# A change to a kernel

A Trainium2 kernel in raw Bass. Each change is traced through the code before it is run; then its result is given, and at the end why.

## The inputs

The reference program's inputs, by name, type and shape:

~~~text
x: float32 [2048, 256]
adj: float32 [2048, 2048]
L0_gnn_weight: float32 [256, 256]
L2_gnn_Wq: float32 [256, 256]
L2_gnn_bq: float32 [256]
L2_gnn_Wk: float32 [256, 256]
L2_gnn_bk: float32 [256]
L2_gnn_Wv: float32 [256, 256]
L2_gnn_bv: float32 [256]
L3_gnn_Wks: float32 [8, 256, 64]
L3_gnn_Wqs: float32 [8, 256, 64]
L3_gnn_Wvs: float32 [8, 256, 64]
L3_gnn_Wo: float32 [8, 64, 256]
~~~

## The kernel

This version passes the check below. Parts that the changes do not touch are left out, as marked.

~~~python
import concourse.bass as bass
from concourse import mybir
from contextlib import ExitStack
F32 = mybir.dt.float32
F32R = mybir.dt.float32r
I32 = mybir.dt.int32
ALU = mybir.AluOpType
ACT = mybir.ActivationFunctionType
AX = mybir.AxisListType
P = 128
N = 2048
D = 256
TILES = N // P
DC = D // P
# ... lines 15 to 17 left out
HELD = 12
REST = TILES - HELD
XT_PARTS = ((0, 2), (2, 4), (4, 8), (8, 12), (12, 16))
NORM_GROUPS = ((0, 4), (4, 8), (8, 12), (12, 14), (14, 16))
# ... lines 22 to 33 left out
def active(t, lag, count=TILES):
    return not isinstance(t, int) or lag <= t < count + lag
def wait(eng, sem, value):
    if not isinstance(value, int) or value > 0:
        eng.wait_ge(sem, value)
# ... lines 39 to 53 left out
def f32(ap):
    return ap.bitcast(F32)
def build(nc, x, xT, adj, adjT, adj_diag, w0, wqT, bq, wkT, bk, wvT, bv, hwk, hwq, hwv, hwvT, hwo, hwo_rows,
          ident_in, out):
    with ExitStack() as ctx:
        def sb(name, shape, dt=F32):
            return ctx.enter_context(nc.sbuf_tensor(name, shape, dt))
# ... lines 61 to 63 left out
        with nc.sbuf_tensor("XT_low", [P, N], F32) as heads, \
                nc.sbuf_tensor("wv_hi", [P, DC, D + 2], F32R) as wv_hi, \
                nc.sbuf_tensor("wv_lo", [P, DC, D + 2], F32R) as wv_lo:
            pass
        XT = sb("XT", [P, DC, N])
        opA_hi = sb("opA_hi", [P, TILES, D], F32R)
        opA_lo = sb("opA_lo", [P, TILES, D], F32R)
        X2 = sb("X2", [P, TILES, D])
        incidences = sb("incidences", [P, 2, N])
        m_hi = sb("m_hi", [P, DC, D], F32R)
        m_lo = sb("m_lo", [P, DC, D], F32R)
        keyT_hi = sb("keyT_hi", [P, DC, N], F32R)
        keyT_lo = sb("keyT_lo", [P, DC, N], F32R)
        with nc.sbuf_tensor("column_pairs", [P, 2, HELD, 2, P], F32) as column_pairs:
            pass
        raw = sb("raw", [P, 2, N])
# ... lines 80 to 85 stand in the diff
        wvT_sb = sb("wvT_sb", [P, DC, D])
        bq_sb = sb("bq_sb", [P, DC])
        bk_sb = sb("bk_sb", [P, DC])
        bv_sb = sb("bv_sb", [P, D])
        wvo_sb = sb("wvo_sb", [P, DC, D])
        ident = sb("ident", [P, P])
        ones = sb("ones", [P, P])
        deg_count = sb("deg_count", [P, 2, TILES])
        deg, count = deg_count[:, 0, :], deg_count[:, 1, :]
        with nc.sbuf_tensor("sign_out", [P, N], mybir.dt.bfloat16) as sign_out:
            pass
# ... lines 97 to 120 left out
        flag_int = sb("flag_int", [1, 1], I32)
        ysum = sb("ysum", [P, 2, D])
        xn = sb("xn", [P, 2, D])
        stats = sb("stats", [P, 2, 6])
        mv = sb("mv", [P, 2, 2])
        veps = sb("veps", [P, 2, 1])
        rstd = sb("rstd", [P, 2, 1])
        stats0 = sb("stats0", [P, TILES, 6])
        mv0 = sb("mv0", [P, TILES, 2])
        veps0 = sb("veps0", [P, TILES])
        rstd0 = sb("rstd0", [P, TILES])
# ... lines 132 to 137 stand in the diff
        nmax = sb("nmax", [P, 2, 1])
        wsum = sb("wsum", [P, 2, 1])
        rsum = sb("rsum", [P, 1])
        y3 = vf
        diag_rc = qf
        stats3 = sb("stats3", [P, 6])
        mv3 = sb("mv3", [P, 2])
        veps3 = sb("veps3", [P, 1])
        rstd3 = sb("rstd3", [P, 1])
        out_tile = sb("out_tile", [P, 2, D])
        wq_rows, wk_rows = out_tile, xT_tile[:, :, :, :].rearrange("p a c q -> p a (c q)")
        psum = ctx.enter_context(nc.psum_tensor("psum", [P, 8, BLK], F32))
        wide = psum[:, 0:CHUNKS, :]
        bank = [psum[:, CHUNKS + i, :] for i in range(4)]
# ... lines 152 to 160 left out
        branch = [ysum[:, 0, :], ysum[:, 1, :], xn[:, 0, :], xn[:, 1, :]]
# ... lines 162 to 169 left out
        wq_rows_out, wk_rows_out = (wide[:, k, :].rearrange("p (k d) -> p k d", k=DC) for k in (2, 3))
# ... lines 171 to 174 left out
        xT_out2 = bank[3][:, D:2 * D].rearrange("p (c q) -> p c q", c=DC)
        attended = bank[2][:, 0:D]
        mixed = bank[2][:, D:2 * D]
# ... lines 178 to 183 left out
        row_summed, row_counted = sem("row_summed"), sem("row_counted")
        ident_added, col_hi, col_lo, col_used = (sem(n) for n in ("ident_added", "col_hi", "col_lo", "col_used"))
        first_hi, first_lo = sem("first_hi"), sem("first_lo")
        rest_ident, rest_hi, rest_lo = (sem(n) for n in ("rest_ident", "rest_hi", "rest_lo"))
        dve_held, pe_held = sem("dve_held"), sem("pe_held")
        consts = sem("consts")
        xw_done, wvo_ps, wvo_ready = sem("xw_done"), sem("wvo_ps"), sem("wvo_ready")
        norms_done, degree_step, flag_step = sem("norms_done"), sem("degree_step"), sem("flag_step")
        deg1_done, dinv_done, rcount_done = sem("deg1_done"), sem("dinv_done"), sem("rcount_done")
        z_hi, z_lo, totals_done = sem("z_hi"), sem("z_lo"), sem("totals_done")
# ... lines 194 to 204 stand in the diff
                        "added stats mv veps rstd normed stored0 stored1 zeroed")
        head_wq, head_wk, head_wv = (stage[:, 0, k * DC * KD:(k + 1) * DC * KD].rearrange("p (c k) -> p c k", c=DC)
                                     for k in range(3))
        head_wo = stage[0:KD, 1, 0:D]
        head_key_hi, head_key_lo = keyT_hi[0:KD, 0, :], keyT_lo[0:KD, 0, :]
        head_value_hi, head_value_lo = opA_hi[:, :, 0:KD], opA_lo[:, :, 0:KD]
        head_qf, head_q_hi, head_q_lo = qf[0:KD, 0, :], q_hi[0:KD, 0, 0:P], q_lo[0:KD, 0, 0:P]
        head_key_out = wide[0:KD, :, :]
        head_value_out = [bank[2 + k][:, :].rearrange("p (t k) -> p t k", t=TILES // 2) for k in range(2)]
        head_q_out = bank[3][0:KD, 0:P]
# ... lines 215 to 237 left out
        def score_order(u):
            return (0, 2, 1, 3) if isinstance(u, int) and u == 0 else range(CHUNKS)
        def mixed_out(u):
            return mixed_late.get(u, mixed) if isinstance(u, int) else mixed
        def next_pair(t, s):
            return t + 1 if s == 1 and active(t, 1, TILES - 2) else None
# ... lines 244 to 247 left out
        def _(sp):
            def rows(j):
                wait(sp, row_summed, j - 3)
                wait(sp, row_counted, j - 3)
# ... lines 252 to 254 left out
            def column_pair(p):
                wait(sp, col_lo, 2 * (p - 1))
# ... lines 257 to 259 left out
            def transposed_rows(k):
                cols = slice(XT_PARTS[k][0] * P, XT_PARTS[k][1] * P)
                sp.dma_start(XT[:, :, cols], xT[:, :, cols]).then_inc(xT_in[k], 16)
# ... lines 263 to 269 left out
            rows(0)
            first_columns(0)
            sp.wait_ge(row_in[0], 16)
            rows(1)
            first_columns(1)
            transposed_rows(1)
            for p in range(1, TILES // 2):
                rows(2 * p)
                column_pair(p)
                rows(2 * p + 1)
# ... lines 280 to 292 left out
            def blocks1(t, s):
                if isinstance(t, int) and t < 2:
                    sp.wait_ge(col_lo, TILES)
                wait(sp, L1["inc"], (t - 1) * 2)
                wait(sp, L1["signs"], t - 1)
                sp.dma_start(raw[:, s, :], adjT[tile_cols(t), :]).then_inc(L1[f"in{s}"], 16)
            over_tiles(sp, blocks1)
            def attention(t, s):
                if active(t, 4):
# ... lines 302 to 304 left out
                if active(t, 0):
                    if isinstance(t, int) and t < 2:
                        sp.wait_ge(L1["inc"], (TILES - 1 + t) * 2)
                        sp.wait_ge(L1["signs"], TILES - 1 + t)
                    wait(sp, L2["tr_ps"], (t - 1) * CHUNKS)
# ... lines 310 to 332 left out
        def _(pool):
# ... lines 334 to 358 left out
            def norm_scale(L, t, s):
                pool.wait_ge(L["mv"], t + 1)
                nc.gpsimd.tensor_tensor(veps[:, s, :], mv[:, s, 1:2], ln_eps, ALU.add).then_inc(L["veps"], 1)
                pool.wait_ge(L["veps"], t + 1)
                nc.gpsimd.tensor_tensor(rstd[:, s, :], veps[:, s, :], minus_half[:, 0:1], ALU.pow)\
                    .then_inc(L["rstd"], 1)
            def keep_rows(L, t, s):
                pool.wait_ge(L["xn"], t + 1)
                if L is L1:
                    nc.gpsimd.tensor_tensor(X2[:, t, :], xn[:, s, :], bv_sb[:, :], ALU.add).then_inc(L["rows"], 1)
                else:
                    nc.gpsimd.tensor_copy(X[:, t, :], xn[:, s, :]).then_inc(L["rows"], 1)
            def group_scale(g):
                lo, hi = NORM_GROUPS[g]
                part = slice(lo, hi)
                mean, var = (mv0[:, part, k:k + 1].rearrange("p t o -> p (t o)") for k in range(2))
                pool.wait_ge(L0["mv"], hi)
# ... lines 376 to 391 left out
            def step1(t, s):
                if active(t, 0):
# ... lines 394 to 396 left out
            over_tiles(pool, step1)
            def step2(t, s):
                if active(t, 0):
                    norm_scale(L2, t, s)
                    keep_rows(L2, t, s)
                if active(t, 1):
                    u = t - 1
                    pool.wait_ge(L2["mv3"], u + 1)
                    nc.gpsimd.tensor_tensor(veps3[:, :], mv3[:, 1:2], ln_eps, ALU.add)\
                        .then_inc(L2["veps3"], 1)
                    pool.wait_ge(L2["veps3"], u + 1)
# ... lines 408 to 414 stand in the diff
                with pool.Fori(0, TILES) as t:
                    pool.wait_ge(G["mv"], t + 1)
                    nc.gpsimd.tensor_tensor(veps3[:, :], mv3[:, 1:2], ln_eps, ALU.add).then_inc(G["veps"], 1)
                    pool.wait_ge(G["veps"], t + 1)
                    nc.gpsimd.tensor_tensor(rstd3[:, :], veps3[:, :], minus_half[:, 0:1], ALU.pow)\
                        .then_inc(G["rstd"], 1)
        @block.scalar
        def _(act):
            act.dma_start(ident[:, :], ident_in).then_inc(ident_in_sem, 16)
            act.dma_start(w0_sb[:, :, :], w0).then_inc(w0_in, 16)
            act.dma_start(XT[:, :, 0:XT_PARTS[0][1] * P], xT[:, :, 0:XT_PARTS[0][1] * P]).then_inc(xT_in[0], 16)
            act.wait_ge(consts, 5)
            nc.scalar.activation(below_one[:, :], ones[:, 0:1], ACT.Copy, scale=-(1.0 - 2.0 ** -24)).then_inc(consts, 1)
            act.wait_ge(consts, 6)
            def degree(j):
                act.wait_ge(row_in[j % 4], loaded(j, j % 4, 4))
                wait(act, row_summed, j)
                nc.scalar.activation(sign_out[:, :], row_slot[j % 4], ACT.Copy,
                                     accum_out=deg[:, j:j + 1]).then_inc(row_summed, 1)
            def columns_hi(j):
# ... lines 435 to 437 left out
                wait(act, col_used, j - 1)
                nc.scalar.activation(split_block(keyT_hi, j), column_block(j), ACT.Copy).then_inc(col_hi, 1)
            def first_columns_hi(half):
# ... lines 441 to 444 left out
                nc.scalar.activation(split_block(keyT_hi, 0)[:, tiles, :], column_block(0)[:, tiles, :], ACT.Copy)\
                    .then_inc(first_hi if half == 0 else col_hi, 1)
            def operand_hi(j):
                act.wait_ge(dinv_done, j + 1)
                act.wait_ge(xw_done, j + 1)
                nc.scalar.activation(opA_hi[:, j, :], xw_out[j % 2], ACT.Copy, scale=dinv[:, j:j + 1]).then_inc(z_hi, 1)
            def rest_split_hi(r):
# ... lines 452 to 456 left out
                nc.scalar.activation(whole_hi[r], row_slot[r], ACT.Copy).then_inc(rest_hi, 1)
            def head_diagonal(t, s):
                wait(act, L1["rc_ps"], t - 1)
                nc.scalar.activation(diag_rc[:, s, :], ident[:, :], ACT.Copy, scale=rcount[:, bass.ds(t, 1)])\
# ... lines 461 to 471 left out
            def weight_norms():
                act.wait_ge(L1["signs"], TILES - 1)
                act.wait_ge(stage_qk_in, 32)
                for s in range(2):
                    wait(act, norms_done, s)
# ... lines 477 to 479 left out
            def relu(u):
                act.wait_ge(L0["acc"], u // 2 * 2 + 2 if u < HELD else u + 1)
                wait(act, L0["y"], u - 3)
                nc.scalar.activation(branch[u % 4], acc0[u], ACT.Relu, scale=dinv[:, u:u + 1]).then_inc(L0["relu"], 1)
            def norm_group(g):
                act.wait_ge(L0["scale"], 4 * g + 4)
                for u in range(*NORM_GROUPS[g]):
                    nc.scalar.activation(X[:, u, :], X[:, u, :], ACT.Identity, bias=shift0[:, u:u + 1],
                                         scale=rstd0[:, u:u + 1]).then_inc(L0["xn"], 1)
            rest_split_hi(0)
            rest_split_hi(1)
            for u in range(6):
                relu(u)
            rest_split_hi(2)
            relu(6)
            relu(7)
            norm_group(0)
            relu(8)
            rest_split_hi(3)
# ... lines 499 to 505 stand in the diff
                head_diagonal(k, k)
            relu(HELD)
            relu(HELD + 1)
            norm_group(2)
            act.wait_ge(F["m_ps"], 1)
            nc.scalar.activation(fold_columns[:, 0:7], fold_columns_out[:, 0:7], ACT.Copy).then_inc(F["columns"], 1)
            relu(HELD + 2)
            norm_group(3)
            relu(HELD + 3)
            norm_group(4)
            act.wait_ge(w_in, 16 * len(later_weights))
            def fold_hi():
                act.wait_ge(F["columns"], 1)
                nc.scalar.activation(m_hi[:, :, :], m_out, ACT.Copy, scale=ATT_SCALE / 2).then_inc(F["hi"], 1)
                nc.scalar.activation(wv_hi[:, :, 0:D], wvT_sb[:, :, :], ACT.Copy).then_inc(F["hi"], 1)
                nc.scalar.activation(wv_hi[:, :, D:D + 2], fold_columns[:, 0:4].rearrange("p (c k) -> p c k", c=DC),
                                     ACT.Copy).then_inc(F["hi"], 1)
                nc.scalar.activation(q_bias[:, :], fold_columns[:, 4:6], ACT.Copy, scale=ATT_SCALE / 2)\
                    .then_inc(F["columns"], 1)
                nc.scalar.activation(row_bias[:, :], fold_columns[:, 6:7], ACT.Copy).then_inc(F["columns"], 1)
            fold_hi()
            def queries_hi(t, o, q_ps):
                act.wait_ge(L2["q_ps"], t + o + 1)
                wait(act, L2["scores"], t * CHUNKS)
                nc.scalar.activation(q_hi[:, o, :], q_ps, ACT.Identity, bias=q_bias[:, o:o + 1])\
                    .then_inc(L2["q_hi"], 1)
            def step1(t, s):
                for q in range(CHUNKS):
                    if q == 1 and isinstance(t, int) and t == TILES + 1:
                        for o in range(DC):
                            queries_hi(0, o, q_first[o])
                    if q == 1 and active(t, 0):
                        act.wait_ge(L1[f"in{s}"], loaded(t, s))
                        wait(act, L1["signs"], t)
                        nc.scalar.activation(sign_out[:, :], raw[:, s, :], ACT.Sign, bias=below_one[:, :],
                                             accum_out=signs[:, bass.ds(t, 1)]).then_inc(L1["signs"], 1)
                    if q == 1 and active(t, 0, TILES - 2):
                        head_diagonal(t + 2, s)
                    if q == 2 and active(t, 3):
                        w = t - 3
                        act.wait_ge(L1["value_ps"], w + 1)
                        nc.scalar.activation(opA_hi[:, w, :], value_out[:, 0:D], ACT.Copy).then_inc(L1["value_hi"], 1)
                        nc.scalar.activation(row_part[:, bass.ds(w, 1)], value_out[:, D:D + 1], ACT.Identity,
                                             bias=row_bias[:, :]).then_inc(L1["row_part"], 1)
                    if q == 3 and active(t, 2):
                        v = t - 2
                        act.wait_ge(L1["xT_ps"], v + 1)
                        wait(act, L1["value_ps"], v - 1)
                        nc.scalar.activation(keyT_hi[:, :, tile_cols(v)], xT_out1, ACT.Copy).then_inc(L1["key_hi"], 1)
                if isinstance(t, int) and t == 3:
                    act.wait_ge(wvo_ps, DC)
                    for c in range(DC):
                        nc.scalar.activation(wvo_sb[:, c, :], wvo_out[c], ACT.Copy).then_inc(wvo_ready, 1)
                    act.wait_ge(wvo_ready, DC)
                    for k, src in ((0, hwq), (1, hwk)):
# ... lines 561 to 566 stand in the diff
                wait(act, L2["attended"], (u - 1) * CHUNKS + q + 1)
                nc.scalar.activation(part_hi[:, q, :], bank[q % 2][:, :], ACT.Copy).then_inc(L2["w_hi"], 1)
            def step2(t, s):
                pair = next_pair(t, s)
                last = isinstance(t, int) and t == TILES
                if active(t, 1):
                    for q in range(CHUNKS if last else CHUNKS - 1):
                        weights_hi(t - 1, q)
                if active(t, 2):
                    u = t - 2
# ... lines 577 to 582 stand in the diff
                if pair is not None:
                    queries_hi(pair, 0, q_out)
                if active(t, 0):
                    act.wait_ge(L2["nmax"], t + 1)
                    wait(act, L2["rsum"], t - 1)
                    nc.scalar.activation(raw[:, s, :], raw[:, s, :], ACT.Exp, bias=nmax[:, s, :],
                                         accum_out=wsum[:, s, :]).then_inc(L2["exp"], 1)
                if pair is not None:
                    queries_hi(pair, 1, q_out)
            over_tiles(act, step2, lag=2, peel=4, tail=2)
            with act.If(needed(act)):
                def head_operands(h):
                    act.wait_ge(G["key_ps"], h + 1)
                    nc.scalar.activation(head_key_hi, head_key_out, ACT.Copy).then_inc(G["key_hi"], 1)
                    act.wait_ge(G["value_ps"], h + 1)
                    for k in range(2):
                        nc.scalar.activation(head_value_hi[:, k * TILES // 2:(k + 1) * TILES // 2, :],
                                             head_value_out[k], ACT.Copy).then_inc(G["value_hi"], 1)
                def tile(n, t):
                    act.wait_ge(G["qf"], n + 1)
                    nc.scalar.activation(head_q_hi, head_qf, ACT.Copy).then_inc(G["q_hi"], 1)
# ... lines 604 to 606 left out
                    for q in range(CHUNKS):
                        act.wait_ge(G["tr_ps"], n * CHUNKS + q + 1)
                        nc.scalar.activation(part_hi[:, q, :], bank[q % 2][:, :], ACT.Copy).then_inc(G["w_hi"], 1)
                    act.wait_ge(G["head_t_ps"], n + 1)
                    nc.scalar.activation(head_T, head_T_out, ACT.Copy).then_inc(G["head_t"], 1)
                heads_and_tiles(act, head_operands, tile)
        @block.vector
        def _(dve):
            def degree(j):
                dve.wait_ge(row_in[j % 4], loaded(j, j % 4, 4))
                wait(dve, row_counted, j)
                nc.vector.tensor_scalar(part_lo[:, :, :].rearrange("p q n -> p (q n)"), row_slot[j % 4], 0.0, 0.0,
                                        ALU.is_gt, ALU.add, accum_out=count[:, j:j + 1]).then_inc(row_counted, 1)
            def columns_lo(j):
                dve.wait_ge(col_hi, j + 1)
                nc.vector.tensor_tensor(split_block(keyT_lo, j), column_block(j), f32(split_block(keyT_hi, j)),
                                        ALU.subtract).then_inc(col_lo, 1)
            def first_columns_lo(half):
                dve.wait_ge(first_hi if half == 0 else col_hi, 1)
                tiles = slice(half * HELD // 2, (half + 1) * HELD // 2)
                nc.vector.tensor_tensor(split_block(keyT_lo, 0)[:, tiles, :], column_block(0)[:, tiles, :],
                                        f32(split_block(keyT_hi, 0)[:, tiles, :]), ALU.subtract)\
                    .then_inc(first_lo if half == 0 else col_lo, 1)
            def operand_lo(j):
                dve.wait_ge(z_hi, j + 1)
                nc.vector.scalar_tensor_tensor(opA_lo[:, j, :], xw_out[j % 2], dinv[:, j:j + 1], f32(opA_hi[:, j, :]),
                                               ALU.mult, ALU.subtract).then_inc(z_lo, 1)
# ... lines 634 to 637 left out
            def rest_split_lo(r):
# ... lines 639 to 641 left out
                nc.vector.tensor_tensor(whole_lo[r], row_slot[r], f32(whole_hi[r]), ALU.subtract).then_inc(rest_lo, 1)
# ... lines 643 to 655 left out
            def statistics(L, u, b):
                dve.wait_ge(L["y"], u + 1)
                nc.vector.bn_stats(stats[:, b, :], ysum[:, b, :]).then_inc(L["stats"], 1)
                dve.wait_ge(L["stats"], u + 1)
                wait(dve, L["rstd"], u - 1)
                own_instruction(dve, dve_held)
                nc.vector.bn_aggr(mv[:, b, :], stats[:, b, :]).then_inc(L["mv"], 1)
            def norm(L, u, b):
                dve.wait_ge(L["rstd"], u + 1)
                wait(dve, L["rows"], u - 1)
                nc.vector.tensor_scalar(xn[:, b, :], ysum[:, b, :], mv[:, b, 0:1], rstd[:, b, :],
                                        ALU.subtract, ALU.mult).then_inc(L["xn"], 1)
# ... lines 668 to 686 left out
            def sum_and_statistics(u):
# ... lines 688 to 692 left out
                nc.vector.bn_stats(stats0[:, u, :], X[:, u, :]).then_inc(L0["stats"], 1)
                dve.wait_ge(L0["stats"], u + 1)
                nc.vector.bn_aggr(mv0[:, u, :], stats0[:, u, :]).then_inc(L0["mv"], 1)
            rest_add_ident(1)
            rest_split_lo(0)
            rest_split_lo(1)
            for u in range(4):
                sum_and_statistics(u)
            rest_add_ident(2)
            for u in range(4, 6):
                sum_and_statistics(u)
            rest_add_ident(3)
            rest_split_lo(2)
# ... lines 706 to 712 stand in the diff
            incidence_degrees()
            for u in range(HELD, HELD + 2):
                sum_and_statistics(u)
            incidence(0, 0, 0)
            sum_and_statistics(HELD + 2)
            incidence(0, 0, 1)
            sum_and_statistics(HELD + 3)
            dve.wait_ge(w_in, 16 * len(later_weights))
            def full_edges():
                dve.wait_ge(L1["signs"], TILES)
# ... lines 723 to 730 left out
                nc.vector.tensor_tensor(signs[:, :], signs[:, :], diag_sign[:, :], ALU.subtract).then_inc(flag_step, 1)
# ... lines 732 to 742 left out
            def queries_lo(t, o, q_ps):
                dve.wait_ge(L2["q_hi"], t + o + 1)
                nc.vector.scalar_tensor_tensor(q_lo[:, o, :], q_ps, q_bias[:, o:o + 1], f32(q_hi[:, o, :]),
                                               ALU.add, ALU.subtract).then_inc(L2["q_lo"], 1)
            def values_fold_lo():
                dve.wait_ge(F["hi"], 3)
                dve.wait_ge(F["columns"], 3)
                nc.vector.tensor_tensor(wv_lo[:, :, 0:D], wvT_sb[:, :, :], f32(wv_hi[:, :, 0:D]), ALU.subtract)\
                    .then_inc(F["lo"], 1)
                nc.vector.tensor_tensor(wv_lo[:, :, D:D + 2], fold_columns[:, 0:4].rearrange("p (c k) -> p c k", c=DC),
                                        f32(wv_hi[:, :, D:D + 2]), ALU.subtract).then_inc(F["lo"], 1)
            def queries_fold_lo():
                nc.vector.scalar_tensor_tensor(m_lo[:, :, :], m_out, ATT_SCALE / 2, f32(m_hi[:, :, :]),
                                               ALU.mult, ALU.subtract).then_inc(F["lo"], 1)
            def step1(t, s):
                if isinstance(t, int) and t == 2:
                    values_fold_lo()
                if isinstance(t, int) and t == TILES + 1:
                    dve.wait_ge(L2["q_hi"], DC)
# ... lines 762 to 767 stand in the diff
                        mask_scores(0, 0, n, chunk)
                if active(t, 0) and not (isinstance(t, int) and t == 0):
                    incidence(t, s, 0)
                if active(t, 2):
                    wait(dve, L1["xT_ps"], t - 3)
                    norm(L1, t - 2, s)
                if active(t, 0) and not (isinstance(t, int) and t == 0):
                    incidence(t, s, 1)
                if isinstance(t, int) and t == 3:
                    queries_fold_lo()
                if active(t, 2):
                    v = t - 2
                    dve.wait_ge(L1["key_hi"], v + 1)
                    nc.vector.tensor_tensor(keyT_lo[:, :, tile_cols(v)], xT_out1, f32(keyT_hi[:, :, tile_cols(v)]),
                                            ALU.subtract).then_inc(L1["key_lo"], 1)
                if active(t, 3):
# ... lines 784 to 786 left out
                    nc.vector.tensor_tensor(opA_lo[:, w, :], value_out[:, 0:D], f32(opA_hi[:, w, :]), ALU.subtract)\
                        .then_inc(L1["value_lo"], 1)
                if active(t, 1):
# ... lines 790 to 804 left out
                dve.wait_ge(flag_step, 9)
                nc.vector.tensor_tensor(flag_int[0:1, :], flag[0:1, 0:1], flag[0:1, 5:6], ALU.add)\
                    .then_inc(flag_step, 1)
            def weights_lo(u, q):
                dve.wait_ge(L2["w_hi"], u * CHUNKS + q + 1)
                nc.vector.tensor_tensor(part_lo[:, q, :], bank[q % 2][:, :], f32(part_hi[:, q, :]),
                                        ALU.subtract).then_inc(L2["w_lo"], 1)
            def layer2_sum(u, b):
                dve.wait_ge(L2["attended"], (u + 1) * CHUNKS)
                dve.wait_ge(L2["exp"], u + 1)
                nc.vector.reciprocal(rsum[:, :], wsum[:, b, :]).then_inc(L2["rsum"], 1)
# ... lines 816 to 821 stand in the diff
                nc.vector.tensor_tensor(y3[:, :], mixed_out(u), xn[:, b, :], ALU.add).then_inc(L2["y3"], 1)
                dve.wait_ge(L2["y3"], u + 1)
                nc.vector.bn_stats(stats3[:, :], y3[:, :]).then_inc(L2["stats3"], 1)
                dve.wait_ge(L2["stats3"], u + 1)
                own_instruction(dve, dve_held)
                nc.vector.bn_aggr(mv3[:, :], stats3[:, :]).then_inc(L2["mv3"], 1)
            def layer3_norm(u, b):
                dve.wait_ge(L2["rstd3"], u + 1)
                wait(dve, L2[f"stored{b}"], (u - b) * 8)
                nc.vector.tensor_scalar(out_tile[:, b, :], y3[:, :], mv3[:, 0:1], rstd3[:, :],
                                        ALU.subtract, ALU.mult).then_inc(L2["out"], 1)
            def row_shift(u, b):
                dve.wait_ge(L2["masked"], (u + 1) * CHUNKS)
                wait(dve, L2["exp"], u - 1)
# ... lines 836 to 838 left out
                nc.vector.scalar_tensor_tensor(nmax[:, b, :], part, nmax[:, b, :], part,
                                               ALU.subtract, ALU.subtract).then_inc(L2["nmax"], 1)
            def step2(t, s):
                pair = next_pair(t, s)
                if isinstance(t, int) and t == 0:
                    mask_scores(0, 0, CHUNKS - 1, CHUNKS - 1)
                    row_shift(0, 0)
                    return
                if isinstance(t, int) and t == 1:
                    needs_general_path()
                if isinstance(t, int) and t == TILES:
                    weights_lo(t - 1, 0)
                    layer3_sum(t - 3, 1 - s)
                    weights_lo(t - 1, 1)
                    layer2_sum(t - 2, s)
                    statistics(L2, t - 2, s)
                    weights_lo(t - 1, 2)
                    norm(L2, t - 2, s)
                    weights_lo(t - 1, 3)
                    layer3_norm(t - 3, 1 - s)
                    return
                if isinstance(t, int) and t == TILES + 1:
                    layer3_sum(t - 3, 1 - s)
                    layer2_sum(t - 2, s)
                    statistics(L2, t - 2, s)
                    norm(L2, t - 2, s)
                    layer3_norm(t - 3, 1 - s)
                    return
                if active(t, 2):
                    layer2_sum(t - 2, s)
                    statistics(L2, t - 2, s)
                if active(t, 1):
                    weights_lo(t - 1, 0)
                if active(t, 2):
                    norm(L2, t - 2, s)
                if active(t, 3):
                    layer3_sum(t - 3, 1 - s)
                if active(t, 1):
                    weights_lo(t - 1, 1)
                if active(t, 0):
                    dve.wait_ge(L2[f"in{s}"], loaded(t, s))
                    wait(dve, L2["mx"], t)
                    mask_scores(t, s, 0, 0)
                    mask_scores(t, s, 1, 1)
                if active(t, 3):
                    layer3_norm(t - 3, 1 - s)
                if active(t, 1):
# ... lines 886 to 891 stand in the diff
                    mask_scores(t, s, 3, 3)
                    row_shift(t, s)
                if pair is not None:
                    for o in range(DC):
                        queries_lo(pair, o, q_out)
            over_tiles(dve, step2, lag=3, peel=4, tail=2)
            with dve.If(needed(dve)):
                dve.wait_ge(L2["out"], TILES)
                dve.wait_ge(L2["xT_all"], TILES)
                dve.wait_ge(L2["stored0"], 16 * TILES // 2)
                dve.wait_ge(L2["stored1"], 16 * TILES // 2)
# ... lines 903 to 907 left out
                def head_operands(h):
                    dve.wait_ge(G["key_hi"], h + 1)
                    nc.vector.tensor_tensor(head_key_lo, head_key_out.rearrange("p q n -> p (q n)"), f32(head_key_hi),
                                            ALU.subtract).then_inc(G["key_lo"], 1)
                    dve.wait_ge(G["value_hi"], h * 2 + 2)
                    for k in range(2):
                        part = slice(k * TILES // 2, (k + 1) * TILES // 2)
                        nc.vector.tensor_tensor(head_value_lo[:, part, :], head_value_out[k],
                                                f32(head_value_hi[:, part, :]), ALU.subtract)\
                            .then_inc(G["value_lo"], 1)
                def tile(n, t):
# ... lines 919 to 921 left out
                    nc.vector.tensor_tensor(head_q_lo, head_qf, f32(head_q_hi), ALU.subtract).then_inc(G["q_lo"], 1)
# ... lines 923 to 940 left out
                    for q in range(CHUNKS):
                        dve.wait_ge(G["w_hi"], n * CHUNKS + q + 1)
                        nc.vector.tensor_tensor(part_lo[:, q, :], bank[q % 2][:, :], f32(part_hi[:, q, :]),
                                                ALU.subtract).then_inc(G["w_lo"], 1)
                    dve.wait_ge(G["exp"], n + 1)
                    nc.vector.reciprocal(rsum[:, :], wsum[:, 0, :]).then_inc(G["rsum"], 1)
                    dve.wait_ge(G["attended"], n + 1)
                    dve.wait_ge(G["rsum"], n + 1)
                    nc.vector.tensor_scalar(head_padded[:, 0:KD], head_attended, rsum[:, :], None, ALU.mult)\
                        .then_inc(G["head"], 1)
                    dve.wait_ge(G["mixed"], n + 1)
# ... lines 952 to 956 left out
                with dve.Fori(0, TILES // 2) as pair:
                    for s in range(2):
                        t = pair * 2 + s
                        nc.vector.bn_stats(stats3[:, :], X[:, t, :]).then_inc(G["stats"], 1)
                        dve.wait_ge(G["stats"], t + 1)
                        own_instruction(dve, dve_held)
                        nc.vector.bn_aggr(mv3[:, :], stats3[:, :]).then_inc(G["mv"], 1)
                        dve.wait_ge(G["rstd"], t + 1)
                        dve.wait_ge(G[f"stored{s}"], pair * 16 + 16)
                        nc.vector.tensor_scalar(out_tile[:, s, :], X[:, t, :], mv3[:, 0:1], rstd3[:, :],
                                                ALU.subtract, ALU.mult).then_inc(G["normed"], 1)
        @block.tensor
        def _(pe):
            def transformed(v):
                wait(pe, z_lo, v - 1)
# ... lines 972 to 1006 left out
            def rest_sum(r):
# ... lines 1008 to 1011 left out
                for j in range(TILES):
                    hi, lo = (whole[r][:, j * P:(j + 1) * P] for whole in (whole_hi, whole_lo))
                    nc.tensor.matmul(acc, hi, opA_hi[:, j, :], start=j == 0, stop=False)
                    nc.tensor.matmul(acc, hi, opA_lo[:, j, :], start=False, stop=False)
                    last = nc.tensor.matmul(acc, lo, opA_hi[:, j, :], start=False, stop=j == TILES - 1)
                last.then_inc(L0["acc"], 1)
            def head_columns(t, s):
                pe.wait_ge(L1["rc_diag"], t + 1)
                wait(pe, L1["heads"], (t - 1) * 2)
# ... lines 1021 to 1026 left out
                    j = q * SUB + k
                    last = nc.tensor.matmul(acc_weighted[s], inc[s][:, j * P:(j + 1) * P], X[:, j, :],
                                            start=j == 0, stop=j == TILES - 1)
                if q == CHUNKS - 1:
                    last.then_inc(L1["acc"], 1)
            def fold_rows():
                pe.wait_ge(w_in, 16 * len(later_weights))
                for rows_out, wT in ((wq_rows_out, wqT_sb), (wk_rows_out, wkT_sb)):
                    for k in range(DC):
                        for c in range(DC):
                            last = nc.tensor.transpose(rows_out[:, k, c * P:(c + 1) * P], wT[:, c, k * P:(k + 1) * P],
# ... lines 1038 to 1045 stand in the diff
                        nc.tensor.matmul(m_out[:, c, :], wq_rows[:, k, cols], wk_rows[:, k, :],
                                         start=k == 0, stop=k == DC - 1)
                    for k in range(DC):
                        nc.tensor.matmul(fold_columns_out[:, 2 * c:2 * c + 2], wq_rows[:, k, cols],
                                         bk_sb[:, k:k + 1].broadcast_to([P, 2]), start=k == 0, stop=k == DC - 1)
                    for k in range(DC):
                        nc.tensor.matmul(fold_columns_out[:, 4 + c:5 + c], wk_rows[:, k, cols], bq_sb[:, k:k + 1],
                                         start=k == 0, stop=k == DC - 1)
                for k in range(DC):
                    last = nc.tensor.matmul(fold_columns_out[:, 6:7], bq_sb[:, k:k + 1].broadcast_to([P, P]),
                                            bk_sb[:, k:k + 1], start=k == 0, stop=k == DC - 1)
                last.then_inc(F["m_ps"], 1)
# ... lines 1058 to 1067 left out
            def queries(t, o, q_ps):
                wait(pe, L2["q_lo"], t + o)
# ... lines 1070 to 1084 left out
            def values(v):
                pe.wait_ge(L1["key_lo"], v + 1)
                wait(pe, L1["value_lo"], v)
                if isinstance(v, int) and v == 0:
                    pe.wait_ge(F["lo"], 2)
                for c in range(DC):
                    hi, lo = (key[:, c, tile_cols(v)] for key in (keyT_hi, keyT_lo))
                    nc.tensor.matmul(value_out, hi, wv_hi[:, c, :], start=c == 0, stop=False)
                    nc.tensor.matmul(value_out, hi, wv_lo[:, c, :], start=False, stop=False)
                    last = nc.tensor.matmul(value_out, lo, wv_hi[:, c, :],
                                            start=False, stop=c == DC - 1)
                last.then_inc(L1["value_ps"], 1)
            def step1(t, s):
                if isinstance(t, int) and t == TILES + 1:
# ... lines 1099 to 1103 left out
                for q in range(CHUNKS):
                    if q == 1 and isinstance(t, int) and t == TILES:
                        pe.wait_ge(L1["key_lo"], 2)
                        pe.wait_ge(F["lo"], 3)
# ... lines 1108 to 1117 left out
                    if q == 1 and isinstance(t, int) and t == TILES + 1:
                        pe.wait_ge(L1["y"], TILES)
                        scores(0, 0, 1)
                    if active(t, 0):
                        if q == 0:
                            if isinstance(t, int) and t < 2:
                                pe.wait_ge(L0["relu"], TILES - 1 + t)
                            wait(pe, L1["y"], t - 1)
                        if isinstance(t, int) and t == 0:
                            pe.wait_ge(L0["xn"], (q + 1) * SUB)
                        incidence_sum(t, s, q)
                        if q == CHUNKS - 1 and active(t, 0, TILES - 2):
                            head_columns(t + 2, s)
                    if q == 0 and active(t, 2):
                        values(t - 2)
                    if q == 0 and isinstance(t, int) and t == 2:
# ... lines 1134 to 1140 left out
                    if q == 2 and active(t, 1):
                        v = t - 1
                        if isinstance(t, int) and t == 1:
                            pe.wait_ge(F["columns"], 1)
                        pe.wait_ge(L1["xn"], v + 1)
                        wait(pe, L1["key_lo"], v)
                        for c in range(DC):
                            last = nc.tensor.transpose(xT_out1[:, c, :], xn[:, 1 - s, c * P:(c + 1) * P], ident[:, :])
                        last.then_inc(L1["xT_ps"], 1)
# ... lines 1150 to 1153 left out
            def transpose_weights(v, b, q):
                if q == 0:
                    pe.wait_ge(L2["exp"], v + 1)
                wait(pe, L2["w_lo"], v * CHUNKS + q - 1)
# ... lines 1158 to 1162 left out
            def attend(v, q):
                if q == 0:
                    wait(pe, L2["y"], v)
                    wait(pe, L2["y3"], v - 1)
                pe.wait_ge(L2["w_lo"], v * CHUNKS + q + 1)
                for k in range(SUB):
                    j = q * SUB + k
                    hi, lo = (part[:, q, k * P:(k + 1) * P] for part in (part_hi, part_lo))
                    nc.tensor.matmul(attended, hi, opA_hi[:, j, :], start=j == 0, stop=False)
                    nc.tensor.matmul(attended, hi, opA_lo[:, j, :], start=False, stop=False)
                    last = nc.tensor.matmul(attended, lo, opA_hi[:, j, :], start=False, stop=j == TILES - 1)
# ... lines 1174 to 1194 stand in the diff
                scores(t, s, q)
            def last_attends():
                v, b = TILES - 1, (TILES - 1) % 2
                transpose_weights(v, b, 2)
                attend(v, 0)
                transpose_weights(v, b, 3)
                attend(v, 1)
                transpose_rows(v - 1, 1 - b, TILES)
                attend(v, 2)
                mix(v - 1, 1 - b)
                attend(v, 3)
            def step2(t, s):
                if isinstance(t, int) and t == 0:
                    return
                if isinstance(t, int) and t == TILES:
                    last_attends()
                    return
                next_ready = isinstance(t, int) and t == TILES - 1
                pair = next_pair(t, s)
                scored, weighed = active(t, 0), active(t, 1)
                first = isinstance(t, int) and t == 1
# ... lines 1216 to 1229 left out
                    score_chunk(t, s, 1)
                if weighed:
                    transpose_weights(t - 1, 1 - s, 2)
                if scored:
                    score_chunk(t, s, 2)
                if active(t, 2):
                    all_read = t + 2 - s if scored else TILES
                    transpose_rows(t - 2, s, min(all_read, TILES) if isinstance(t, int) else all_read)
                if weighed:
                    transpose_weights(t - 1, 1 - s, 3)
# ... lines 1240 to 1246 stand in the diff
                if weighed:
                    if first:
                        pe.wait_ge(flag_step, 7)
                    attend(t - 1, 0)
                    attend(t - 1, 1)
                if pair is not None:
                    queries(pair, 1, q_out)
                if weighed:
                    if next_ready:
                        transpose_weights(t, s, 0)
# ... lines 1257 to 1261 left out
            with pe.If(needed(pe)):
# ... lines 1263 to 1278 left out
                def tile(n, t):
# ... lines 1280 to 1300 left out
                    for q in range(CHUNKS):
                        pe.wait_ge(G["w_lo"], n * CHUNKS + q + 1)
                        for k in range(SUB):
                            j = q * SUB + k
                            hi, lo = (part[:, q, k * P:(k + 1) * P] for part in (part_hi, part_lo))
                            nc.tensor.matmul(head_attended, hi, head_value_hi[:, j, :], start=j == 0, stop=False)
                            nc.tensor.matmul(head_attended, hi, head_value_lo[:, j, :], start=False, stop=False)
                            last = nc.tensor.matmul(head_attended, lo, head_value_hi[:, j, :], start=False,
# ... lines 1309 to 1313 left out
                    nc.tensor.matmul(head_mixed, head_T[0:KD, :], head_wo, start=True, stop=True)\
                        .then_inc(G["mixed"], 1)
                heads_and_tiles(pe, head_operands, tile)
def kernel(x, adj, L0_gnn_weight, L2_gnn_Wq, L2_gnn_bq, L2_gnn_Wk, L2_gnn_bk, L2_gnn_Wv, L2_gnn_bv,
# ... lines 1318 to 1327 left out
    arrays = dict(
        x=x.reshape(TILES, P, D).transpose(1, 0, 2),
        xT=chunked(x.T),
# ... lines 1331 to 1353 left out
~~~

## The check

Each version is built for the chip and then run in the instruction-level simulator with its race detector on. The run must end, and the outputs must be finite and agree with the reference within bounds. A version can fail by a data race, a semaphore race, a deadlock, NaN or inf, wrong values, a read of memory that it has not written, or a refusal by the build. The simulator fills memory that was never written with NaN and refuses most reads of bytes that still belong to an earlier tile.

## Change 1, to the kernel above

~~~diff
--- before.py
+++ after.py
@@ -80,6 +80,8 @@
         stage = sb("stage", [P, 2, HK * D // P])
         part_hi = sb("part_hi", [P, CHUNKS, BLK], F32R)
         part_lo = sb("part_lo", [P, CHUNKS, BLK], F32R)
+        with nc.sbuf_tensor("wvo_lo", [P, DC, D], F32R) as wvo_lo:
+            pass
         w0_sb = sb("w0_sb", [P, DC, D])
         wqT_sb = sb("wqT_sb", [P, DC, D])
         wkT_sb = sb("wkT_sb", [P, DC, D])
@@ -132,6 +134,9 @@
         mean_rstd0 = sb("mean_rstd0", [P, TILES])
         shift0 = sb("shift0", [P, TILES])
         xT_tile = sb("xT_tile", [P, 2, DC, P])
+        x3T_hi = sb("x3T_hi", [P, 2, DC, P], F32R)
+        x3T_lo = sb("x3T_lo", [P, 2, DC, P], F32R)
+        wvo_hi = sb("wvo_hi", [P, DC, D], F32R)
         vf = sb("vf", [P, D])
         qf = sb("qf", [P, DC, P])
         mx = sb("mx", [P, CHUNKS])
@@ -194,11 +199,11 @@
         def named(prefix, names):
             return {n: sem(f"{prefix}_{n}") for n in names.split()}
         L0 = named("l0", "acc relu y stats mv scale xn")
-        F = named("fold", "rows_ps wq_rows wk_rows m_ps hi lo columns")
+        F = named("fold", "rows_ps rows m_ps hi lo columns")
         L1 = named("l1", "in0 in1 rc_diag rc_ps heads inc acc y stats mv veps rstd xn rows "
                          "signs xT_ps key_hi key_lo value_ps row_part value_hi value_lo")
         L2 = named("l2", "in0 in1 q_ps q_hi q_lo scores masked mx nmax exp tr_ps w_hi w_lo attended "
-                         "rsum y stats mv veps rstd xn rows xT_ps xT xT_all mixed "
+                         "rsum y stats mv veps rstd xn rows xT_ps xT xT_lo xT_all mixed "
                          "y3 stats3 mv3 veps3 rstd3 out stored0 stored1")
         G = named("l3", "weights key_ps key_hi key_lo value_ps value_hi value_lo adj_in q_ps qf q_hi q_lo "
                         "scores penalty taken masked mx exp tr_ps w_hi w_lo attended rsum head head_t_ps head_t mixed "
@@ -408,7 +413,7 @@
                     nc.gpsimd.tensor_tensor(rstd3[:, :], veps3[:, :], minus_half[:, 0:1], ALU.pow)\
                         .then_inc(L2["rstd3"], 1)
                 if active(t, 0):
-                    pool.wait_ge(L2["xT"], t + 1)
+                    pool.wait_ge(L2["xT"], t * 2 + 2)
                     nc.gpsimd.tensor_copy(XT[:, :, tile_cols(t)], xT_tile[:, s, :, :]).then_inc(L2["xT_all"], 1)
             over_tiles(pool, step2, lag=1)
             with pool.If(needed(pool)):
@@ -499,7 +504,7 @@
             for u in range(9, HELD):
                 relu(u)
             act.wait_ge(F["rows_ps"], 1)
-            nc.scalar.activation(wq_rows[:, :, :], wq_rows_out, ACT.Copy).then_inc(F["wq_rows"], 1)
+            nc.scalar.activation(wq_rows[:, :, :], wq_rows_out, ACT.Copy).then_inc(F["rows"], 1)
             norm_group(1)
             act.wait_ge(rcount_done, 1)
             for k in range(2):
@@ -561,6 +566,9 @@
                         act.dma_start(stage[:, k, :], src).then_inc(stage_qk_in, 16)
                 if isinstance(t, int) and t == TILES - 2:
                     weight_norms()
+                if isinstance(t, int) and t == TILES - 2:
+                    act.wait_ge(wvo_ready, DC)
+                    nc.scalar.activation(wvo_hi[:, :, :], wvo_sb[:, :, :], ACT.Copy).then_inc(wvo_ready, 1)
             over_tiles(act, step1, lag=3, peel=4, tail=2)
             def weights_hi(u, q):
                 act.wait_ge(L2["tr_ps"], u * CHUNKS + q + 1)
@@ -577,6 +585,7 @@
                     act.wait_ge(L2["xT_ps"], u + 1)
                     wait(act, L2["mixed"], u - 1)
                     wait(act, L2["xT_all"], u - 1)
+                    nc.scalar.activation(x3T_hi[:, s, :, :], xT_out2, ACT.Copy).then_inc(L2["xT"], 1)
                     nc.scalar.activation(xT_tile[:, s, :, :], xT_out2, ACT.Copy).then_inc(L2["xT"], 1)
                 if active(t, 1) and not last:
                     weights_hi(t - 1, CHUNKS - 1)
@@ -706,7 +715,7 @@
             for u in range(6, 9):
                 sum_and_statistics(u)
             dve.wait_ge(F["rows_ps"], 2)
-            nc.vector.tensor_copy(wk_rows, wk_rows_out).then_inc(F["wk_rows"], 1)
+            nc.vector.tensor_copy(wk_rows, wk_rows_out).then_inc(F["rows"], 1)
             rest_split_lo(3)
             for u in range(9, HELD):
                 sum_and_statistics(u)
@@ -762,6 +771,9 @@
                     for o in range(DC):
                         queries_lo(0, o, q_first[o])
                     full_edges()
+                    dve.wait_ge(wvo_ready, DC + 1)
+                    nc.vector.tensor_tensor(wvo_lo[:, :, :], wvo_sb[:, :, :], f32(wvo_hi[:, :, :]), ALU.subtract)\
+                        .then_inc(wvo_ready, 1)
                 if isinstance(t, int) and t == TILES + 2:
                     dve.wait_ge(L2["in0"], 16)
                     for n, chunk in enumerate(score_order(0)[:3]):
@@ -816,6 +828,11 @@
                 dve.wait_ge(L2["rsum"], u + 1)
                 nc.vector.scalar_tensor_tensor(ysum[:, b, :], attended, rsum[:, :], X2[:, u, :],
                                                ALU.mult, ALU.add).then_inc(L2["y"], 1)
+            def transposed_rows_lo(u, b):
+                dve.wait_ge(L2["xT"], 2 * u + 1)
+                wait(dve, L2["mixed"], u - 1)
+                nc.vector.tensor_tensor(x3T_lo[:, b, :, :], xT_out2, f32(x3T_hi[:, b, :, :]), ALU.subtract)\
+                    .then_inc(L2["xT_lo"], 1)
             def layer3_sum(u, b):
                 dve.wait_ge(L2["mixed"], u + 1)
                 wait(dve, L2["out"], u)
@@ -886,6 +903,8 @@
                     weights_lo(t - 1, 2)
                 if active(t, 0):
                     mask_scores(t, s, 2, 2)
+                if active(t, 2):
+                    transposed_rows_lo(t - 2, s)
                 if active(t, 1):
                     weights_lo(t - 1, 3)
                 if active(t, 0):
@@ -1038,8 +1057,7 @@
                                                        ident[:, :])
                     last.then_inc(F["rows_ps"], 1)
             def fold_products():
-                pe.wait_ge(F["wq_rows"], 1)
-                pe.wait_ge(F["wk_rows"], 1)
+                pe.wait_ge(F["rows"], 2)
                 for c in range(DC):
                     cols = slice(c * P, (c + 1) * P)
                     for k in range(DC):
@@ -1174,21 +1192,26 @@
                 last.then_inc(L2["attended"], 1)
             def transpose_rows(u, b, queries_read):
                 pe.wait_ge(L2["xn"], u + 1)
-                wait(pe, L2["xT"], u)
+                wait(pe, L2["xT"], u * 2)
+                wait(pe, L2["xT_lo"], u)
                 pe.wait_ge(L2["q_lo"], queries_read)
                 for c in range(DC):
                     last = nc.tensor.transpose(xT_out2[:, c, :], xn[:, b, c * P:(c + 1) * P], ident[:, :])
                 last.then_inc(L2["xT_ps"], 1)
             def mix(u, b):
-                pe.wait_ge(L2["xT"], u + 1)
+                pe.wait_ge(L2["xT_lo"], u + 1)
+                if isinstance(u, int) and u == 0:
+                    pe.wait_ge(wvo_ready, DC + 2)
                 if isinstance(u, int) and u in mixed_late:
                     pe.wait_ge(L2["masked"], (TILES - 1) * CHUNKS + u - (TILES - 3) + 1)
                 else:
                     wait(pe, L2["y3"], u)
                     pe.wait_ge(L2["y"], u + 1)
                 for c in range(DC):
-                    last = nc.tensor.matmul(mixed_out(u), xT_tile[:, b, c, :], wvo_sb[:, c, :],
-                                            start=c == 0, stop=c == DC - 1)
+                    nc.tensor.matmul(mixed_out(u), x3T_hi[:, b, c, :], wvo_hi[:, c, :], start=c == 0, stop=False)
+                    nc.tensor.matmul(mixed_out(u), x3T_hi[:, b, c, :], wvo_lo[:, c, :], start=False, stop=False)
+                    last = nc.tensor.matmul(mixed_out(u), x3T_lo[:, b, c, :], wvo_hi[:, c, :],
+                                            start=False, stop=c == DC - 1)
                 last.then_inc(L2["mixed"], 1)
             def score_chunk(t, s, q):
                 pe.wait_ge(L2["masked"], (t - 1) * CHUNKS + q + 1)
@@ -1240,7 +1263,8 @@
                 if scored:
                     score_chunk(t, s, 3)
                 if pair is not None:
-                    wait(pe, L2["xT"], t - 1)
+                    wait(pe, L2["xT"], (t - 1) * 2)
+                    wait(pe, L2["xT_lo"], t - 1)
                     queries(pair, 0, q_out)
                 if active(t, 2):
                     mix(t - 2, s)
~~~

### Trace

1. The hunks in order.
- `wvo_lo` is opened and closed before `w0_sb`, so the two share an address. Both are [P, 2, 256] at 4 bytes, 2048 bytes per partition.
- `x3T_hi`, `x3T_lo` and `wvo_hi` are new, 2048 bytes each.
- `F["rows"]` replaces `wq_rows` and `wk_rows`, and `L2["xT_lo"]` is new.
- Pool now waits for `L2["xT"]` at `t * 2 + 2`.
- ACT's `wq_rows` copy increments `F["rows"]`.
- ACT step1 at t=14 writes `wvo_hi`.
- ACT step2 gains a copy of `xT_out2` (bank 3) into `x3T_hi`.
- DVE's `wk_rows` copy increments `F["rows"]`.
- DVE step1 at t=17 writes `wvo_lo`.
- DVE gains `transposed_rows_lo`, and a call to it in the general body of step2.
- PE's `fold_products` waits for 2. `transpose_rows`, `mix` and the wait before `queries(pair, 0, q_out)` use the new counts, and `mix` becomes three products per chunk.

2. Does `wvo_lo` destroy live data? `w0_sb` is the operand of layer 0's transform. `operand_hi(j)` waits for `xw_done >= j+1`, and `operand_lo(j)` on DVE waits for `z_hi >= j+1`. If the left-out calls cover all 16 tiles, DVE has seen the PE reads of `w0_sb` long before step1 t=17. The transform lines themselves are not printed. The growth of 6 KiB cannot be totalled from the printed parts.

3. Can `F["rows"]` be met by the wrong increment? It has two increments, one from ACT and one from DVE, and the printed wait is for 2. That needs both, so either order serves.

4. `wvo_ready`: the two `wvo_sb` copies at t=3 bring it to 2. ACT at t=14 waits for 2, writes `wvo_hi` and brings it to 3. DVE at t=17 waits for 3, writes `wvo_lo` and brings it to 4. `mix(0)` waits for 4, and step2 peels its early trips, so u=0 is an int. Every value has a single source in order. `wvo_hi` and `wvo_lo` are thus written before the first matmul.

5. `L2["xT"]` counts: for row tile u, ACT raises it to 2u+1 with `x3T_hi` and to 2u+2 with `xT_tile`. Pool waits for 2t+2 before reading `xT_tile`, which covers the second copy. `transpose_rows(u)` waits for 2u and for `xT_lo >= u`, so both ACT reads and the DVE read of tile u-1 precede the overwrite. ACT overwrites `x3T_hi[s]` for u only after `mixed >= u-1`, which covers u-2, the last user of that slot. `x3T_lo` has the same guard. For u=5 the guard is 4, so mixes 0 to 3 are complete and slot 1 was last used by 3.

6. Operand legality: the new matmuls take float32r operands from SBUF. Their output is 256 columns, half a bank. `start` is true only on the first product at c=0, and `stop` on the last. The DVE subtract has one PSUM input (`xT_out2`) and one SBUF input, within the limit in the Trainium skill's PSUM page. No fault here.

7. Can ACT and DVE meet in bank 3? ACT copies `xT_out2` to `x3T_hi` (count 2u+1), then reads `xT_out2` again for `xT_tile`. DVE waits only for `dve.wait_ge(L2["xT"], 2 * u + 1)`, then reads `xT_out2` as well. Nothing orders ACT's second read with the DVE read. The Trainium skill's PSUM page counts two engines' reads of one bank and quadrant as a collision. Both are reads of unchanging data, so whether the check reports the pair is not shown by any printed line. This stands as a possible fault from u=0 on.

8. Does the new DVE call block in a general trip? Take t=5, u=3. DVE has finished `weights_lo(4, 2)` and `mask_scores(5, s, 2, 2)`, then needs `xT >= 7`. ACT issues that copy after `weights_hi(4, 0..2)` and needs `xT_ps >= 4`. PE issues `transpose_rows(3)` after `score_chunk(5, s, 2)`. It needs `xn >= 4`, which DVE gave by `norm(L2, 3, s)` earlier in the trip, `xT >= 6` and `xT_lo >= 3`, which trips 2 to 4 supplied. `mix(3)` then waits for `xT_lo >= 4`, which this call gives. The middle trip runs.

9. Do the last trips also make the call? DVE's step2 at t=16 enters `if isinstance(t, int) and t == TILES:`. It runs `weights_lo(15, 0)`, `layer3_sum(13)`, `weights_lo(15, 1)`, `layer2_sum(14)`, `statistics`, `weights_lo(15, 2)`, `norm(L2, 14)`, `weights_lo(15, 3)` and `layer3_norm(13)`, then `return`. No `transposed_rows_lo` is in it. At t=17 the branch `t == TILES + 1` runs `layer3_sum(14)`, `layer2_sum(15)`, `statistics`, `norm(L2, 15)`, `layer3_norm(14)` and returns, again without the call. The only added call is in the general body, behind both returns. At t=18 `active(t, 2)` is false, because 18 < 18 fails.

10. Count `xT_lo`: the body is reached with `active(t, 2)` for t=2 to 15, which is 14 increments for u=0 to 13. The final value is 14. The tail trips are ints, as the existing tests against `TILES` and `TILES + 1` need, so the early branches are really taken.

11. Follow PE at t=16. `last_attends` has v=15. `transpose_rows(14, ...)` waits for `xT >= 28` and `xT_lo >= 14`, both reachable. After `attend(v, 2)` comes `mix(14, 0)`, whose first line is `pe.wait_ge(L2["xT_lo"], u + 1)`, a wait for 15. Nothing on any engine increments beyond 14, so PE stops there. `L2["mixed"]` stays at 14.

12. Does that stop the rest? DVE at t=16 finishes what needs attention chunks already issued. At t=17 `layer3_sum(14)` begins with `dve.wait_ge(L2["mixed"], u + 1)`, a wait for 15, and blocks. The last output tiles are never made. The run cannot end on any schedule.

13. Weighing. The missing calls for u=14 and u=15 in DVE's two early-return branches leave PE waiting for 15 with a maximum of 14, which is certain. The unordered ACT and DVE reads in bank 3 come earlier in time but are only a possible report. The handoffs of `wvo_ready` and `F["rows"]` close. The forecast is a hang at `mix(14)`, with a bank conflict as the second candidate.

Verdict before the run: it deadlocks (chance of passing: 2 in 100).

### Result

The version failed with a data race.

~~~text
PsumBankConflict: PSUM bank conflict (core 0): DVE READ(psum) and the earlier Activation READ(psum) both use PSUM bank 7, partitions 0-31, and nothing orders them: the earlier instruction is Activation instruction #198 and engine DVE is only synchronized with Activation instructions through #197.
Prior Instruction I-1099 : ACT Activation out=[dt.float32@xT_tile_set:[[512, 128], [1, 256]]] in=[dt.float32@psum_set+3840:[[4096, 128], [1, 256]], 0, 1, 0] func=ActivationFunctionType.Copy  update:S[l2_xT]++1
Current Instruction I-1941 : DVE TensorTensor wait:S[l2_xT]>=1 out=[dt.float32r@x3T_lo_set:[[512, 128], [1, 256]]] in=[dt.float32@psum_set+3840:[[4096, 128], [1, 256]], dt.float32@x3T_hi_set:[[512, 128], [1, 256]]] op=AluOpType.subtract  update:S[l2_xT_lo]++1
  F
~~~

## Trying a fix

Step 7 found this race: ACT #198 is the `xT_tile` copy, while DVE's wait for 1 covers only #197, `x3T_hi`, in PSUM bank 7. The repair needs count 2u+2. Steps 9 to 11 also hold: both tail branches need the missing `transposed_rows_lo` call.

~~~diff
--- before.py
+++ after.py
@@ -830,5 +830,5 @@
                                                ALU.mult, ALU.add).then_inc(L2["y"], 1)
             def transposed_rows_lo(u, b):
-                dve.wait_ge(L2["xT"], 2 * u + 1)
+                dve.wait_ge(L2["xT"], 2 * u + 2)
                 wait(dve, L2["mixed"], u - 1)
                 nc.vector.tensor_tensor(x3T_lo[:, b, :, :], xT_out2, f32(x3T_hi[:, b, :, :]), ALU.subtract)\
@@ -873,4 +873,5 @@
                     norm(L2, t - 2, s)
                     weights_lo(t - 1, 3)
+                    transposed_rows_lo(t - 2, s)
                     layer3_norm(t - 3, 1 - s)
                     return
@@ -880,4 +881,5 @@
                     statistics(L2, t - 2, s)
                     norm(L2, t - 2, s)
+                    transposed_rows_lo(t - 2, s)
                     layer3_norm(t - 3, 1 - s)
                     return
~~~

Waiting for 2u+2 puts both ACT reads before DVE's, and ACT's second copy needs nothing from that DVE call. The two tail calls raise `xT_lo` from 14 to 16, after `norm` releases the transposes and, at t=16, after `weights_lo(15, 3)`. The counts therefore close for `mix(14)` and `mix(15)`. Hidden bank use in left-out lines and the unprinted `mixed_late` placement remain the main risks; a pass is likely. Chance of passing: 87 in 100.

The patched version passed the check.

The pass confirms that the three hunks together end the run without a reported conflict; it was not run on a chip. The patch cures the race by ordering ACT's second read of `xT_out2` before DVE's. It gives up the overlap of that read with the DVE subtract, which the bank rule forbids. No run tested the two tail calls alone; their need rests on the count of 14 against a wait for 15.

## Why change 1 failed

The rule is in the message and in the Trainium skill's PSUM page: two engines in one bank and quadrant at once collide, reads against reads included. Before the change ACT alone read `xT_out2`, once per row tile. A chip would be harmed when the two reads overlap: that page gives error 1004 and wrong data for colliding readers.

The tail calls rest on another rule: a wait can end only if its count is reached. The failing run stopped at the race and never got that far.

The trace in hindsight. Step 7 found the pair and its wait, then left it as only "a possible fault", on the ground that both are "reads of unchanging data". That ground was not tested against the rule the step had just cited, which counts reads against reads. The message names two reads of one bank and complains of a missing order ("nothing orders them"), not of an actual overlap, so this pair is reported although both only read unchanging data.

Step 13 then ranked a stop at u=14 above a conflict met at u=0 and called the conflict a candidate only. Steps 9 to 12 hold by the printed code. The patched version no longer has that fault, since both early-return branches now make the call. Step 6's "No fault here" covers legality of operands and stands.

To carry over. When a change makes a second engine read a PSUM bank that another engine also reads, check that the new read is ordered before or after each of the other engine's reads (a wait that covers the last of them is one way), because the check reports two unordered reads of one bank and quadrant, and on a chip they collide when they overlap.
